# A change to a kernel

A Trainium2 kernel in raw Bass. Each change is traced through the code before it is run; then its result is given, and at the end why.

## The inputs

From the reference program:

~~~python
kernel_name = 'mk_gps_d2_gnn_r16_e8c618'
~~~

The reference program's inputs, by name, type and shape:

~~~text
x: float32 [3125, 256]
src: int32 [100000]
dst: int32 [100000]
edge_type_64: int32 [100000]
edge_weight: float32 [100000]
edge_weight_n2: float32 [100000]
L0_gnn_query_emb: float32 [256]
L0_gnn_Wq: float32 [256, 256]
L0_gnn_bq: float32 [256]
L0_gnn_Wk: float32 [256, 256]
L0_gnn_bk: float32 [256]
L0_gnn_Wv: float32 [256, 256]
L0_gnn_bv: float32 [256]
L0_gnn_rel_w: float32 [64, 64]
L0_gnn_Wo: float32 [256, 256]
L0_gnn_bo: float32 [256]
L0_gnn_gamma: float32 [256]
L0_gnn_beta: float32 [256]
L0_mix_Wq: float32 [4, 256, 256]
L0_mix_Wk: float32 [4, 256, 256]
L0_mix_Wv: float32 [4, 256, 256]
L0_mix_Wo: float32 [4, 256, 256]
L0_mix_bo: float32 [4, 256]
L0_mix_ln1_g: float32 [4, 256]
L0_mix_ln1_b: float32 [4, 256]
L0_mix_W1: float32 [4, 256, 1024]
L0_mix_b1: float32 [4, 1024]
L0_mix_W2: float32 [4, 1024, 256]
L0_mix_b2: float32 [4, 256]
L0_mix_ln2_g: float32 [4, 256]
L0_mix_ln2_b: float32 [4, 256]
L0_ffn_gate_w: float32 [256, 16]
L0_ffn_gate_b: float32 [16]
L0_ffn_w1: float32 [16, 256, 512]
L0_ffn_w2: float32 [16, 256, 512]
L0_ffn_w3: float32 [16, 512, 256]
L1_gnn_gamma: float32 [256]
L1_gnn_beta: float32 [256]
L1_gnn_W_in: float32 [256, 256]
L1_gnn_b_in: float32 [256]
L1_gnn_W_out: float32 [256, 256]
L1_gnn_b_out: float32 [256]
L1_gnn_W_x2i: float32 [512, 512]
L1_gnn_b_x2i: float32 [512]
L1_gnn_W_h2h: float32 [256, 512]
L1_mix_Wqkv: float32 [1536, 256]
L1_mix_Wout: float32 [256, 512]
L1_mix_bout: float32 [256]
L1_ffn_attention_mask: float32 [8, 1, 1, 256]
L1_ffn_wr: float32 [256, 1]
L1_ffn_br: float32 [1]
L1_ffn_w1: float32 [256, 1024]
L1_ffn_b1: float32 [1024]
L1_ffn_w2: float32 [1024, 256]
L1_ffn_b2: float32 [256]
~~~

## The kernel

This version passes the check below. Parts that the changes do not touch are left out, as marked.

~~~python
import struct
import concourse.bass as bass
from concourse import mybir
from contextlib import ExitStack
F32 = mybir.dt.float32
BF16 = mybir.dt.bfloat16
I32 = mybir.dt.int32
ALU = mybir.AluOpType
ACT = mybir.ActivationFunctionType
AX = mybir.AxisListType
ds = bass.ds
N = 3125
D = 256
P = 128
NT = -(-N // P)
# ... lines 16 to 23 left out
LAYERS = 4
SW = 1024
# ... lines 26 to 37 stand in the diff
TOP, LOW = SW.bit_length() - 1, P.bit_length() - 1
SORTING = (0, 1, 2)
SLOTS = (0, 2, 4, 6, 8, 10, 12, 14, 15)
RB = 220
SR = RB // 2
MT = 8
NP = NT * P
# ... lines 45 to 48 left out
HEADS, HD, NREL = 4, 64, 64
NX, HX, PICK = 16, 512, 2
# ... lines 51 to 54 left out
def need(eng, sem, value):
    if not isinstance(value, int) or value > 0:
        eng.wait_ge(sem, value)
# ... lines 58 to 60 left out
def tile(i, u, k, unroll, count):
    t, r = i * unroll + (u - k), (u - k) % unroll
    return not isinstance(t, int) or 0 <= t < count, t, r
# ... lines 64 to 66 left out
def at(t):
    return ds(t, 1)
class LinAtt:
# ... lines 70 to 74 left out
        sb = lambda name, shape, dt=F32: k.sb(c, "l_" + name, shape, dt)
# ... lines 76 to 83 left out
        self.KV, self.SQ = sb("KV", [P, 2, LI]), sb("SQ", [P, 2, LI])
# ... lines 85 to 117 left out
        for ch in range(2):
# ... lines 119 to 121 left out
    def first(self, T):
# ... lines 123 to 251 left out
        for ch in range(2):
# ... lines 253 to 255 left out
class Kernel:
# ... lines 257 to 260 left out
    def sb(self, ctx, name, shape, dt=F32):
        return ctx.enter_context(self.nc.sbuf_tensor(name, shape, dt))
    def pb(self, ctx, name, shape, dt=F32):
        return ctx.enter_context(self.nc.psum_tensor(name, shape, dt))
    def sem(self, name):
        s = self.sems.enter_context(self.nc.semaphore(name))
        self.live.append(s)
        return s
    def soft_sems(self, name, n):
        return [self.ctx.enter_context(self.nc.semaphore(f"{name}{i}")) for i in range(n)]
# ... lines 271 to 283 left out
        self.identf = identf = self.sb(c, "identf", [P, P])
# ... lines 285 to 288 left out
        self.eps = eps = self.sb(c, "eps", [P, 1])
# ... lines 290 to 312 left out
    def finish_stats(self, dve, st, mean, var, n):
        dve.tensor_tensor(mean, st[:, 0:n, 1], st[:, 0:n, 4], ALU.subtract)
        dve.tensor_tensor(var, st[:, 0:n, 2], st[:, 0:n, 5], ALU.add)
        dve.drain()
        dve.tensor_tensor(mean, mean, mean, ALU.mult)
        dve.tensor_scalar(var, var, 1.0 / D, None, ALU.mult)
        dve.drain()
        dve.scalar_tensor_tensor(out=var, in0=mean, scalar=0.25, in1=var, op0=ALU.mult, op1=ALU.add)
        dve.drain()
        dve.tensor_tensor(mean, st[:, 0:n, 1], st[:, 0:n, 4], ALU.add)
        dve.drain()
        return dve.tensor_scalar(mean, mean, 0.5, None, ALU.mult)
# ... lines 325 to 332 left out
    def open_up(self):
        nc, a, XN, RES = self.nc, self.a, self.XN, self.RES
# ... lines 335 to 339 left out
        s_cf, s_ct, s_cr, s_cd, s_park, s_rec = (n(f"q_{x}") for x in ("cf", "ct", "cr", "cd", "park", "rec"))
        HC, HL, HH = 28, 64, N // 64 + 1
        NB = EC // (2 * HC)
        K, SG, SP = self.KEYS, self.SG, self.SP
        with ExitStack() as c:
# ... lines 345 to 350 left out
            DI, SI, TI = sb("di", [P, EC], I32), sb("si", [P, EC], I32), sb("ti", [P, EC], I32)
# ... lines 352 to 648 left out
    def place_pairs(self, pool, count):
        for _ in range(count):
            if self.placed < EU:
                i = self.placed
                half = 0 if i < ALONE else i // 2 % 2
                if i == 0:
                    pool.wait_ge(self.s_zero[0], 16 * FILL)
                if half and self.landed[1] == 0:
                    pool.wait_ge(self.s_zero[1], 16 * FILL)
                if i % 2 == 0:
                    need(pool, self.s_sc[half], 16 * self.landed[half])
                pool.indirect_dma_start(self.pairs[half], bass.IndirectOffsetOnAxis(self.FARC[:, i:i + 1].bitcast(I32), 0),
                                        self.REC[:, i, 0:4].bitcast(F32), None, compute_op=ALU.add).then_inc(self.s_sc[half], 16)
                self.placed += 1
                self.landed[half] += 1
# ... lines 664 to 666 left out
    def fill(self, eng, first, end):
        rows = NP // FILL
        for b in range(first, end):
            table, done = self.pairs[b // FILL], self.s_zero[b // FILL]
            part = table[b % FILL * rows * NP:(b % FILL + 1) * rows * NP, :].rearrange("(p d) c -> p (d c)", p=P).rearrange("p (k z) -> p k z", z=NZ)
            eng.dma_start(part, self.ZERO[:, :].unsqueeze(1).to_broadcast([P, 2 * rows * NP // P // NZ, NZ])).then_inc(done, 16)
# ... lines 673 to 679 stand in the diff
        s_in, s_lin, s_st, s_sf, s_rt, s_half, s_re, s_th, s_tp = (self.sem(f"k_{x}") for x in ("in", "lin", "st", "sf", "rt", "half", "re", "th", "tp"))
        VB, DLC, NDR, blk, a = self.VB, self.DLC, self.NDR, self.blk, self.a
        with ExitStack() as c:
            W, bias, q01 = self.Wqkv, self.brow, self.cols[:, 0:2]
# ... lines 684 to 686 left out
            DI, SI, TI, YI = (sb(x, [P, SW], I32) for x in ("di", "si", "ti", "yi"))
            SIDX = sb("sidx", [P, SR, 2 * ROW])
# ... lines 689 to 701 left out
            with nc.Block() as block:
                @block.sync
# ... lines 704 to 709 stand in the diff
                    def step(i, u):
                        on, t, r = tile(i, u, 1, NU, NT)
                        if on:
                            sp.wait_ge(s_kv, t + 1)
                            sp.dma_start(self.kv_tab[ds(t * P, P), :].rearrange("p (j d) -> p j d", j=2), kv[:, r % 2, :, :]).then_inc(s_out[r % 2], 16)
                    steps(sp, NT, NU, 1, step)
                    sp.wait_ge(s_out[0], 16 * (NT - NT // 2))
                    sp.wait_ge(s_st, 32)
# ... lines 718 to 726 stand in the diff
                    dve.tensor_scalar(q01, q01, 0.1, None, ALU.mult).then_inc(s_q, 1)
# ... lines 728 to 736 left out
                    first = DI[:, :].rearrange("p (r j) -> p r j", j=ROW)[:, :, 0]
# ... lines 738 to 755 left out
                    def step(i, u):
# ... lines 757 to 779 left out
                        if u + i * NU == 16:
# ... lines 781 to 788 left out
                            for half in range(2):
                                part = slice(half * NREL, (half + 1) * NREL)
# ... lines 791 to 815 left out
                def _(pe):
                    pe.wait_ge(self.s_front, LOADED)
                    def step(i, u):
                        on, t, r = tile(i, u, 0, NU, NT)
                        if on:
                            need(pe, s_tt, t - 1)
                            pe.transpose(pt[r % 2][:, 0, :], XN[:, t, 0:P], self.identf[:, :])
                            pe.transpose(pt[r % 2][:, 1, :], XN[:, t, P:], self.identf[:, :]).then_inc(s_tr, 1)
# ... lines 824 to 853 left out
    def load_types(self, sp, q):
        h, t = q % AHEAD, q * HB2
        sp.dma_start(self.dlb[:, h, :, :], self.dl_tab[ds(t * P, HB2 * P)].partition_broadcast(P)).then_inc(self.s_bc[h], 16)
        sp.dma_start(self.tyb[:, h, :, :], self.ty_tab[ds(t * (ROW * P), HB2 * ROW * P)].partition_broadcast(P)).then_inc(self.s_bc[h], 16)
    def att_rows(self, keep):
        nc, a, QS = self.nc, self.a, self.QS
# ... lines 860 to 876 stand in the diff
            t1, S = sb("t1", [P, 2, ROW, D]), sb("S", [P, 2, 2, ROW + 1, HEADS])
            VW = sb("VW", [P, NV, ROW, HEADS, HD + 1])
# ... lines 879 to 884 stand in the diff
            with nc.Block() as block:
                @block.sync
                def _(sp):
                    def step(i, u):
                        on, t, r = tile(i, u, 0, UB, RB)
# ... lines 890 to 895 stand in the diff
                            sp.dma_start(self.row_tab[ds(t * P, P), :], arow[:, r % AU, :]).then_inc(s_out[r % AU], 16)
# ... lines 897 to 911 stand in the diff
                        dve.wait_ge(s_bc[g], 32 * (q // AHEAD + 1))
                        need(dve, s_q, HB2 * (q - NH + 1))
                        for w, here in enumerate((self.pcol, pc2)):
                            dve.tensor_scalar(ohT[:, h, w, :, :], dlb[:, g, :, :], here[:, :], None, ALU.is_equal)
# ... lines 916 to 921 stand in the diff
                        if q + 2 < RB // 2:
# ... lines 923 to 934 stand in the diff
                            for t in both:
                                dve.tensor_tensor(t1[:, t % 2, :, :], t1[:, t % 2, :, :], pq[t % NQ][:, 0:D].unsqueeze(1).to_broadcast([P, ROW, D]), ALU.mult).then_inc(s_k, 1)
# ... lines 937 to 942 left out
                            dve.tensor_tensor(x, x, self.VB[:, ds(2 * q * ROW, 2 * ROW)].rearrange("p (x j) -> p x j", x=2).unsqueeze(3).to_broadcast([P, 2, ROW, HEADS]), ALU.add)
                            dve.drain()
# ... lines 945 to 972 stand in the diff
                        on, t, r = tile(i, u, 0, UB, RB)
                        if on:
                            b, h, g = t % NQ, t // HB2 % NH, t % HB2
# ... lines 976 to 986 left out
                            last.then_inc(s_q, 1)
                        on, t, r = tile(i, u, 3, UB, RB)
                        if on:
                            pe.wait_ge(s_va, t + 1)
                            pe.wait_ge(s_vw, t + 1)
                            need(pe, s_ev, t - (NA - 1))
# ... lines 993 to 1076 stand in the diff
        MROW, ACC, NDR = self.MROW, self.ACC, self.NDR
        n = self.sem
        s_nd, s_ed, s_nb, s_mt, s_me, s_run, s_rt, s_rc, s_init, s_top, s_bt, s_dx, s_w = (n(f"n_{x}") for x in (
            "nd", "ed", "nb", "mt", "me", "run", "rt", "rc", "init", "top", "bt", "dx", "w"))
        s_oh, s_sc, s_pv, s_acc = (n(f"n_{x}") for x in ("oh", "sc", "pv", "acc"))
# ... lines 1082 to 1088 stand in the diff
            MT, SCN = sb("MT", [P, HEADS, NR]), sb("SCN", [P, 2, HEADS, NR])
            PEN, ends = sb("PEN", [P, 2, NR]), sb("ends", [P, 4, HEADS])
            edge, cin, run = sb("edge", [1, 2, P]), sb("cin", [HEADS, 4, P]), sb("run", [HEADS, 2, P + 2])
            init = sb("init", [P, 8])
            W = sb("W", [P, RB, HEADS])
            pt = [self.pb(c, f"n_pt{b}", [P, 512]) for b in range(2)]
# ... lines 1095 to 1113 stand in the diff
            dirs = (slice(None), slice(None, None, -1))
# ... lines 1115 to 1127 stand in the diff
                            need(sp, s_pv, t - UB)
# ... lines 1129 to 1135 stand in the diff
                def _(pool):
                    self.place_pairs(pool, NODES)
# ... lines 1138 to 1153 stand in the diff
                    dve.tensor_tensor(PEN[:, 0, 1:], NDR[:, 1:], NDR[:, 0:NR - 1], ALU.not_equal)
                    dve.tensor_tensor(PEN[:, 1, 0:NR - 1], NDR[:, 1:], NDR[:, 0:NR - 1], ALU.not_equal)
# ... lines 1156 to 1169 left out
                    dve.tensor_copy(ends[:, 0, :], SCN[:, 0, :, NR - 1])
                    dve.tensor_copy(ends[:, 1, :], SCN[:, 1, :, 0])
# ... lines 1172 to 1181 stand in the diff
                    for s in range(2):
                        last = dve.tensor_tensor_scan(run[:, s, 1:P + 1][:, dirs[s]], cin[:, 2 + s, dirs[s]], cin[:, s, dirs[s]], -BIG, ALU.add, ALU.max)
# ... lines 1184 to 1204 left out
                    def step(i, u):
# ... lines 1206 to 1208 left out
                        if on:
                            need(dve, s_pv, t - (UB - 1))
                            dve.tensor_scalar(oh[:, r % UB, :], self.iota_t[:, 0:P], self.DLC[:, at(t)], None, ALU.is_equal).then_inc(s_oh, 1)
                        on, t, r = tile(i, u, 2, 2 * UB, RB)
                        if on:
# ... lines 1214 to 1216 left out
                            for w in range(2):
                                into = ACC[:, ds(k, 2), :][:, w, :]
# ... lines 1219 to 1222 left out
                    steps(dve, RB, 2 * UB, 2, step)
                    for _ in tail:
# ... lines 1225 to 1233 stand in the diff
                    act.wait_ge(s_dx, 1)
                    act.activation(W[:, :, :], W[:, :, :], ACT.Exp).then_inc(s_w, 1)
# ... lines 1236 to 1252 left out
                def _(pe):
                    ident = self.identf
                    tail = self.tail_on_pe(pe)
# ... lines 1256 to 1298 left out
    def att_out(self):
        nc, a = self.nc, self.a
        ACC, XN, RES = self.ACC, self.XN, self.RES
# ... lines 1302 to 1307 left out
        with ExitStack() as c:
# ... lines 1309 to 1318 left out
            with nc.Block() as block:
                @block.sync
                def _(sp):
                    sp.dma_start(W[:, :, :], a["L0_gnn_Wo"].rearrange("(c p) f -> p c f", p=P)).then_inc(s_in, 16)
                    sp.dma_start(gamma[:, :], a["L0_gnn_gamma"].partition_broadcast(P)).then_inc(s_in, 16)
                    for g in range(NT // 5):
                        part = slice(g * 5, g * 5 + 5)
# ... lines 1326 to 1375 left out
                def _(act):
                    act.wait_ge(s_rd, 1)
                    def own(t):
# ... lines 1379 to 1429 left out
        for first, size, x in ((4, 2, "ln2_g"), (6, 2, "ln2_b"), (8, 8, "b1")):
# ... lines 1431 to 1433 left out
    def mix0(self):
        nc, a, H = self.nc, self.a, self.RES
        MH, MD, FF, FC, GT = 8, 32, 1024, 8, 5
        SCALE = MD ** -0.25
        NG, GH, NB = NT // GT, GT * P // 2, NT * 4 // 5
# ... lines 1439 to 1443 left out
        S = {x: n("m_" + x) for x in names}
        S0 = dict(zip(("pc0", "pc1", "pwf"), self.soft_sems("m_first", 3)))
        s = lambda x: S0[x] if x in S0 else S[x]
        with ExitStack() as c:
# ... lines 1448 to 1450 left out
            g1, b1, g2, b2, bf = (self.cols[:, x:x + k] for x, k in ((0, 2), (2, 2), (4, 2), (6, 2), (8, FC)))
            mean, rstd = sb("mean", [P, NT]), sb("rstd", [P, NT])
            row, rowT = sb("rows", [P, 2, D]), sb("rowT", [P, 2, 2, P])
            QK = sb("QK", [P, NT, 2 * D])
            VX = sb("VX", [P, NT, 2, P + 1])
# ... lines 1456 to 1459 left out
            flat = VX[:, :, :, :].rearrange("p t c n -> p (t c n)")
            W1 = flat[:, 0:2 * FF].rearrange("p (c f) -> p c f", c=2)
            W2 = flat[:, 2 * FF:2 * FF + FC * D].rearrange("p (c f) -> p c f", c=FC)
            G = QK[:, 0:10, :].rearrange("p t c -> p (t c)").rearrange("p (f n) -> p f n", f=FC)
            hT = QK[:, 10:15, :].rearrange("p t c -> p (t c)")[:, 0:2 * GT * P].rearrange("p (c n) -> p c n", c=2)
            frow = QK[:, 15:18, :].rearrange("p t c -> p (t c)")[:, 0:GT * D].rearrange("p (j d) -> p j d", j=GT)
# ... lines 1466 to 1476 left out
            for layer in range(LAYERS):
# ... lines 1478 to 1481 left out
                NF = len(front)
# ... lines 1483 to 1485 left out
                own = lambda m: m % 2 if m < NF else 0
                first = lambda g: NF + sum(back[:g])
# ... lines 1488 to 1511 left out
                def place_cells(dve, m):
                    found, sums = met[own(m)], self.REC[:, edges(m), 0:4].bitcast(F32)
# ... lines 1514 to 1673 left out
                                dve.tensor_scalar(frow[:, j, :], H[:, t, :], mean[:, t:t + 1], rstd[:, t:t + 1], ALU.subtract, ALU.mult).then_inc(s("frow"), 1)
# ... lines 1675 to 1690 left out
                                dve.tensor_tensor(H[:, t, :], H[:, t, :], py[j % 2], ALU.add).then_inc(s("fh"), 1)
# ... lines 1692 to 1911 left out
        act.activation(rstd, rstd, ACT.Sqrt, bias=self.eps[:, :]).then_inc(s_sd, 1)
# ... lines 1913 to 1919 left out
    def route(self, ctx, xs_tab):
        nc, a, XN = self.nc, self.a, self.XN
# ... lines 1922 to 1928 left out
        s_in, s_st, s_sd, s_xn, s_tr, s_tt, s_mm, s_lg, s_d, s_e, s_oh, s_pf, s_xt, s_one, s_id, s_io, s_park, s_meta = (n(f"r_{x}") for x in (
            "in", "st", "sd", "xn", "tr", "tt", "mm", "lg", "d", "e", "oh", "pf", "xt", "one", "id", "io", "park", "meta"))
        CW = 10
# ... lines 1932 to 2124 left out
    def experts(self, xs_tab, ys_tab):
# ... lines 2126 to 2129 left out
        XU, XR, YR, BACK = 4, 8, 4, 11
        s_out = [n(f"e_out{i}") for i in range(YR)]
# ... lines 2132 to 2255 left out
        nc, a, XN = self.nc, self.a, self.XN
        n = self.sem
        s_w, s_in, s_st, s_rt, s_xn, s_sum, s_cen, s_sqr, s_sq, s_var, s_sd, s_row, s_col, s_q, s_p, s_pr, s_g, s_ge, s_bz = (n(f"b_{x}") for x in (
            "w", "in", "st", "rt", "xn", "sum", "cen", "sqr", "sq", "var", "sd", "row", "col", "q", "p", "pr", "g", "ge", "bz"))
        s_park, s_land, s_all, s_ys = n("b_park"), n("b_land"), n("b_all"), [n(f"b_ys{g}") for g in range(NT // 5)]
# ... lines 2261 to 2415 left out
        first, second = (x[t * P * NP:(t + 1) * P * NP, :].rearrange("(p d) c -> p (d c)", p=P) for x in self.pairs)
# ... lines 2417 to 2429 left out
        nc, RES, XN = self.nc, self.RES, self.XN
        n = self.sem
        s_in, s_add, s_tr, s_ev, s_om, s_ao = (n(f"w_{x}") for x in ("in", "add", "tr", "ev", "om", "ao"))
        s_sum = self.s_sum
        NG = -(-NT // 2)
        NQ = NT // 2
# ... lines 2436 to 2530 left out
        nc, a, XN, RES, G = self.nc, self.a, self.XN, self.RES, self.G
# ... lines 2532 to 2534 left out
        s_res = [n(f"g_res{i}") for i in range(NT // CH)]
# ... lines 2536 to 2630 left out
        nc, a, XN, RES = self.nc, self.a, self.XN, self.RES
        FF, FC, GT = 1024, 8, 5
        NG, GH = NT // GT, GT * P // 2
# ... lines 2634 to 2636 left out
        s_tr, s_tt, s_u, s_gel, s_y, s_yr, s_yb, s_res, s_out = (n(f"f_{x}") for x in ("tr", "tt", "u", "gel", "y", "yr", "yb", "res", "out"))
# ... lines 2638 to 2649 left out
            ROW, HIT = sb("ROW", [P, NT * P]), sb("HIT", [P, NT * P])
# ... lines 2651 to 2812 left out
        self.kv_tab, self.row_tab = self.dram("kv_tab", [NP, 2 * D]), self.dram("row_tab", [RB * P, HEADS * (HD + 1)])
# ... lines 2814 to 2816 left out
        self.res_tab = self.dram("res_tab", [NP, D])
        self.stage(self.constants)
        self.XN = self.sb(self.ctx, "XN", [P, NT, D])
        self.RES, self.rst = self.sb(self.ctx, "RES", [P, NT, D]), self.sb(self.ctx, "rst", [P, NT, 6])
# ... lines 2821 to 2895 left out
~~~

## The check

Each version is built for the chip and then run in the instruction-level simulator with its race detector on. The run must end, and the outputs must be finite and agree with the reference within bounds. A version can fail by a data race, a semaphore race, a deadlock, NaN or inf, wrong values, a read of memory that it has not written, or a refusal by the build. The simulator fills memory that was never written with NaN and refuses most reads of bytes that still belong to an earlier tile. The race detector takes semaphore waits and drains, with what follows from them, as order. Queue order serves between TensorE's matmuls and transposes, except in the row-tile case below; on another engine it does not order a compute instruction's write after an earlier compute instruction's read, whatever the distance. It also counts as data races, when nothing orders them, two engines on one PSUM bank and 32-partition quadrant, reads included; two matmuls from different row tiles of one tiling mode into one bank and quadrant; and two Pool instructions in which different Q7 cores both read or both write the same 16 partitions, the cores being counted from each operand's start partition. A wait on an engine's compute instruction covers its earlier compute instructions. Most reads of SBUF or PSUM bytes last written under another tensor's name are refused, padding included.

## Change 1, to the kernel above

~~~diff
--- before.py
+++ after.py
@@ -26,12 +26,13 @@
 ROW = 4
 UB = 8
 HB2, AHEAD = 2, 2
-BESIDE = (28, 176, 172, 80)
+BESIDE = (28, 163, 170, 69)
 FRONTS = (tuple(range(4, NT, 2)), tuple(range(12, NT)), (5, 7, 9, 10, 11, 13, 15, 16, 17, 19, 21, 23, 24), tuple(t for t in range(4, NT) if t not in (10, 17)))
 BACKS = ((3, 3, 3, 3, 2), (3, 3, 3, 3, 2), (3, 3, 3, 3, 2), ())
 ALONE = 40
-NODES = 186
-LAST = 0
+FC, AHEADS, TAILS, KB = 8, 16, 3, 6
+NODES = 140
+LAST = 14
 NZ = 640
 FILL = 25
 EARLY = 11
@@ -673,7 +674,7 @@
     def project(self):
         nc, a, XN = self.nc, self.a, self.XN
         QS = self.QS
-        s_q = self.sem("p_q")
+        s_q, s_park = self.sem("p_q"), self.sem("p_park")
         s_tr, s_tt, s_mm = (self.sem(f"p_{x}") for x in ("tr", "tt", "mm"))
         s_kv, s_vq = self.sem("p_kv"), self.sem("p_vq")
         s_out = [self.sem(f"p_out{i}") for i in range(2)]
@@ -704,6 +705,7 @@
                 def _(sp):
                     for half in range(2):
                         sp.dma_start(relf[half * NREL:(half + 1) * NREL, :], a["L0_gnn_rel_w"]).then_inc(s_in, 16)
+                    sp.dma_start(self.res_tab.rearrange("(t p) d -> p t d", p=P), self.RES[:, :, :]).then_inc(s_park, 16)
                     sp.wait_ge(s_lin, 1)
                     sp.dma_start(self.ty_tab.rearrange("(p c) -> p c", p=P), YB[:, :]).then_inc(s_st, 16)
                     sp.dma_start(self.dl_tab.rearrange("(p c) -> p c", p=P), LB[:, :]).then_inc(s_st, 16)
@@ -718,9 +720,10 @@
                     for q in range(AHEAD):
                         self.load_types(sp, q)
                     sp.wait_ge(s_out[1], 16 * (NT // 2))
+                    sp.wait_ge(s_park, 16)
                 @block.gpsimd
                 def _(pool):
-                    self.place_pairs(pool, 50)
+                    self.place_pairs(pool, 46)
                 @block.vector
                 def _(dve):
                     dve.wait_ge(self.s_front, LOADED)
@@ -860,17 +863,24 @@
         n = self.sem
         MROW = self.MROW = self.sb(keep, "MROW", [P, RB, HEADS])
         s_oh, s_q, s_k, s_d, s_ex, s_va, s_vw, s_a, s_ev = (n(f"a_{x}") for x in ("oh", "q", "k", "d", "ex", "va", "vw", "a", "ev"))
-        AU, OWN = 4, 5
-        NQ, NA, NV, NH = 4, 4, 4, 3
+        AU = 4
+        NQ, NA, NV, NH = 4, 2, 4, 3
         s_bc = self.s_bc
-        s_got, s_out = self.soft_sems("a_got", UB), self.soft_sems("a_out", AU)
+        s_got, s_out = self.soft_sems("a_got", KB), self.soft_sems("a_out", AU)
         HV = 1
         with ExitStack() as c:
             sb = lambda name, shape, dt=F32: self.sb(c, "a_" + name, shape, dt)
             pb = lambda name, shape, dt=F32: self.pb(c, "a_" + name, shape, dt)
-            own = sb("KV", [P, OWN, ROW, 2 * D])
-            lent = self.XN[:, :, :].rearrange("p t d -> p (t d)")[:, 0:(UB - OWN) * ROW * 2 * D].rearrange("p (r j d) -> p r j d", j=ROW, d=2 * D)
-            KV = [own[:, r, :, :] for r in range(OWN)] + [lent[:, r, :, :] for r in range(UB - OWN)]
+            own = sb("KV", [P, KB - 1, ROW, 2 * D])
+            lent = self.RES[:, :, :].rearrange("p t d -> p (t d)")
+            KV = [own[:, r, :, :] for r in range(KB - 1)] + [lent[:, 0:2048].rearrange("p (j d) -> p j d", j=ROW)]
+            self.fG = lent[:, 2048:4096].rearrange("p (f n) -> p f n", f=FC)
+            self.fR = lent[:, 4096:6144].rearrange("p (r j d) -> p r j d", r=4, j=2)
+            self.s_fr = self.soft_sems("a_fr", 4)
+            s_back = n("a_fb")
+            self.tail_places()
+            self.tail_buffers(2, lambda x: n("a_f" + x))
+            s_wf, s_fst, s_fsd, s_fnm = (n(f"a_{x}") for x in ("wf", "fst", "fsd", "fnm"))
             rel3, relS, pc2, pc64, dlb, tyb = self.rel3, self.relS, self.pc2, self.pc64, self.dlb, self.tyb
             ohT = self.brow[:, :, :].rearrange("p j d -> p (j d)").bitcast(BF16).rearrange("p (h w g n) -> p h w g n", h=NH, w=2, g=HB2)
             otT = sb("otT", [P, NH, HB2, ROW * P], BF16)
@@ -879,6 +889,10 @@
             arow = self.Wqkv[:, :, :].rearrange("p c f -> p (c f)")[:, 0:AU * HEADS * (HD + 1)].rearrange("p (r d) -> p r d", r=AU)
             pq = [pb(f"pq{b}", [P, 512]) for b in range(NQ)]
             pa = [pb(f"pa{b}", [P, 512]) for b in range(NA)]
+            pf = [pb(f"pf{b}", [P, 512]) for b in range(2)]
+            self.fpt = [x[:, 0:D].rearrange("p (c n) -> p c n", c=2) for x in pf]
+            self.fy, self.fu = [x[:, D:] for x in pf], [pf[x % 2][:, x // 2 * D:(x // 2 + 1) * D] for x in range(4)]
+            FROM = 8
             rel = [x[:, D:D + ROW * HD].rearrange("p (j d) -> p j d", j=ROW) for x in pq]
             sums = [x[:, 0:HEADS * (HD + 1)] for x in pa]
             deep = [P, ROW, HEADS, HD]
@@ -890,6 +904,16 @@
                         if on and r % HB2 == 0 and t // HB2 >= AHEAD:
                             sp.wait_ge(s_oh, t // HB2 - AHEAD + 1)
                             self.load_types(sp, t // HB2)
+                        if on and t == 0:
+                            self.load_pair(sp, 0)
+                            self.tail_load(sp, s_wf)
+                        if on and t % 24 == 4 and 0 < t // 24 + 1 < AHEADS // 2:
+                            g = t // 24 + 1
+                            if g >= 4:
+                                sp.wait_ge(s_back, 16 * (g - 3))
+                            self.load_pair(sp, g)
+                        if on and t % 24 == 22 and 0 < t // 24 <= AHEADS // 2:
+                            self.store_pair(sp, t // 24 - 1, s_back)
                         on, t, r = tile(i, u, 10, UB, RB)
                         if on:
                             sp.wait_ge(s_ev, t + 1)
@@ -897,15 +921,18 @@
                     steps(sp, RB, UB, 10, step)
                     for r in range(AU):
                         sp.wait_ge(s_out[r], 16 * (RB // AU))
+                    sp.wait_ge(s_back, 16 * (AHEADS // 2))
                 @block.gpsimd
                 def _(pool):
                     for t in range(RB):
-                        need(pool, s_va, t - (UB - 1))
-                        need(pool, s_vw, t - (UB - 1))
+                        need(pool, s_va, t - (KB - 1))
+                        need(pool, s_vw, t - (KB - 1))
                         for j in range(ROW):
-                            pool.indirect_dma_start(KV[t % UB][:, j, :], None, self.kv_tab, bass.IndirectOffsetOnAxis(self.SIDX[:, t * ROW + j:t * ROW + j + 1], 0)).then_inc(s_got[t % UB], 16)
+                            pool.indirect_dma_start(KV[t % KB][:, j, :], None, self.kv_tab, bass.IndirectOffsetOnAxis(self.SIDX[:, t * ROW + j:t * ROW + j + 1], 0)).then_inc(s_got[t % KB], 16)
                 @block.vector
                 def _(dve):
+                    tail = self.pairs_on_dve(dve, s_wf)
+                    self.finish_stats(dve, self.rst, self.fmean, self.frstd, NT).then_inc(s_fst, 1)
                     dve.memset(S[:, :, :, ROW, :], LEAST)
                     def onehots(q):
                         g, h = q % AHEAD, q % NH
@@ -916,6 +943,10 @@
                         dve.tensor_scalar(otT[:, h, :, :], tyb[:, g, :, :], pc64[:, :], None, ALU.is_equal).then_inc(s_oh, 1)
                     onehots(0)
                     onehots(1)
+                    dve.wait_ge(s_fsd, 1)
+                    dve.reciprocal(self.frstd, self.frstd)
+                    dve.drain()
+                    dve.scalar_tensor_tensor(out=self.fneg, in0=self.fmean, scalar=-1.0, in1=self.frstd, op0=ALU.mult, op1=ALU.mult).then_inc(s_fnm, 1)
                     byhead = lambda x: x.rearrange("p j (h d) -> p j h d", h=HEADS)
                     for q in range(RB // 2 + 1):
                         on, s, both = q < RB // 2, q % 2, range(2 * q, 2 * q + 2)
@@ -923,12 +954,12 @@
                             onehots(q + 2)
                         for t in both if on else ():
                             dve.wait_ge(s_q, t + 1)
-                            dve.wait_ge(s_got[t % UB], 16 * ROW * (t // UB + 1))
-                            dve.tensor_tensor(byhead(t1[:, t % 2, :, :]), byhead(KV[t % UB][:, :, 0:D]), rel[t % NQ].unsqueeze(2).to_broadcast(deep), ALU.add)
+                            dve.wait_ge(s_got[t % KB], 16 * ROW * (t // KB + 1))
+                            dve.tensor_tensor(byhead(t1[:, t % 2, :, :]), byhead(KV[t % KB][:, :, 0:D]), rel[t % NQ].unsqueeze(2).to_broadcast(deep), ALU.add)
                         for t in range(2 * q - 2, 2 * q) if q else ():
                             v = t % NV
                             dve.wait_ge(s_ex, q)
-                            dve.tensor_tensor(VW[:, v, 0:HV, :, 0:HD], KV[t % UB][:, 0:HV, D:].rearrange("p j (h d) -> p j h d", h=HEADS),
+                            dve.tensor_tensor(VW[:, v, 0:HV, :, 0:HD], KV[t % KB][:, 0:HV, D:].rearrange("p j (h d) -> p j h d", h=HEADS),
                                               VW[:, v, 0:HV, :, HD:].to_broadcast([P, HV, HEADS, HD]), ALU.mult).then_inc(s_vw, 1)
                         if on:
                             dve.drain()
@@ -945,28 +976,43 @@
                             dve.tensor_reduce(top, S[:, s, :, :, :].rearrange("p x j h -> p x h j"), AX.X, ALU.max)
                             dve.drain()
                             dve.tensor_tensor(x, x, top.unsqueeze(2).to_broadcast([P, 2, ROW, HEADS]), ALU.subtract).then_inc(s_d, 1)
+                            for t in range(2 * q - 1, 2 * q + 1):
+                                if t >= FROM:
+                                    next(tail, None)
+                    for _ in tail:
+                        pass
                 @block.scalar
                 def _(act):
+                    tail = self.pairs_on_act(act, s_wf, s_fnm)
+                    act.wait_ge(s_fst, 1)
+                    act.activation(self.frstd, self.frstd, ACT.Sqrt, bias=self.eps[:, :]).then_inc(s_fsd, 1)
                     for q in range(RB // 2 + 1):
                         if q < RB // 2:
                             v = 2 * q % NV
                             act.wait_ge(s_d, q + 1)
                             need(act, s_a, 2 * q + 2 - NV)
                             act.activation(VW[:, v:v + 2, :, :, HD:].squeeze(4), S[:, q % 2, :, 0:ROW, :], ACT.Exp).then_inc(s_ex, 1)
+                        for e in range(2 * q - 2, 2 * q) if q else ():
+                            act.wait_ge(s_a, e + 1)
+                            need(act, s_out[e % AU], 16 * (e // AU))
+                            act.activation(arow[:, e % AU, :], sums[e % NA], ACT.Copy).then_inc(s_ev, 1)
+                        if q < RB // 2:
                             act.wait_ge(s_ex, q + 1)
                             for t in range(2 * q, 2 * q + 2):
                                 for j in range(HV, ROW):
                                     for h in range(HEADS):
-                                        last = act.activation(VW[:, t % NV, j, h, 0:HD], KV[t % UB][:, j, D + h * HD:D + (h + 1) * HD], ACT.Copy, scale=VW[:, t % NV, j, h, HD:])
+                                        last = act.activation(VW[:, t % NV, j, h, 0:HD], KV[t % KB][:, j, D + h * HD:D + (h + 1) * HD], ACT.Copy, scale=VW[:, t % NV, j, h, HD:])
                                 last.then_inc(s_va, 1)
-                        for e in range(2 * q - 2, 2 * q) if q else ():
-                            act.wait_ge(s_a, e + 1)
-                            need(act, s_out[e % AU], 16 * (e // AU))
-                            act.activation(arow[:, e % AU, :], sums[e % NA], ACT.Copy).then_inc(s_ev, 1)
+                            for t in range(2 * q - 1, 2 * q + 1):
+                                if t >= FROM:
+                                    next(tail, None)
+                    for _ in tail:
+                        pass
                 @block.tensor
                 def _(pe):
                     regs = [pe.alloc_register(f"a_blk{j}") for j in range(UB)]
                     at_blk = [None]
+                    tail = self.pairs_on_pe(pe, s_wf)
                     def step(i, u):
                         if u % UB == 0 and (not isinstance(i, int) or (i + u // UB) * UB < RB):
                             at_blk[0] = self.load_blocks(pe, regs, i + u // UB, 0)
@@ -993,84 +1039,192 @@
                             for e in range(ROW):
                                 last = pe.matmul(sums[t % NA], self.identf[:, :], VW[:, t % NV, e, :, :], start=e == 0, stop=e == ROW - 1)
                             last.then_inc(s_a, 1)
+                        on, t, r = tile(i, u, 0, UB, RB)
+                        if on and t >= FROM:
+                            next(tail, None)
                     steps(pe, RB, UB, 3, step)
-    def tail_rows(self, dve, g, j):
-        t = g * self.GT + j
-        need(dve, self.s_ftr, t - self.GT + 1)
-        dve.tensor_scalar(self.frow[:, j, :], self.RES[:, t, :], self.fmean[:, t:t + 1], self.frstd[:, t:t + 1], ALU.subtract, ALU.mult).then_inc(self.s_frow, 1)
-    def tail_bias(self, dve, g):
-        these = self.RES[:, g * self.GT:(g + 1) * self.GT, :]
-        dve.tensor_tensor(these, these, self.fbrow.unsqueeze(1).to_broadcast([P, self.GT, D]), ALU.add)
+                    for _ in tail:
+                        pass
+    def tail_places(self):
+        flat = self.XN[:, :, :].rearrange("p t d -> p (t d)")
+        self.fW1, self.fW2 = flat[:, 0:2048].rearrange("p (c f) -> p c f", c=2), flat[:, 2048:4096].rearrange("p (c f) -> p c f", c=FC)
+        self.fbrow, self.fcols, self.fbeta = flat[:, 4864:5120], flat[:, 5120:5132], flat[:, 5132:5388]
+        self.fmean, self.frstd, self.fneg = (flat[:, 5388 + k * NT:5388 + (k + 1) * NT] for k in range(3))
+        self.fspare = flat[:, 5463:5464]
+    def tail_buffers(self, GT, sem):
+        flat = self.XN[:, :, :].rearrange("p t d -> p (t d)")
+        self.fhT = flat[:, 4096:4096 + 2 * GT * P].rearrange("p (c n) -> p c n", c=2)
+        self.frow = flat[:, 5464:5464 + GT * D].rearrange("p (j d) -> p j d", j=GT)
+        self.s_frow, self.s_ftr, self.s_ftt, self.s_u, self.s_gel, self.s_fy, self.s_fh = (sem(x) for x in ("frow", "ftr", "ftt", "u", "gel", "fy", "fh"))
+    def tail_load(self, sp, done):
+        w = lambda x: self.a["L0_mix_" + x][at(LAYERS - 1), :].squeeze(0)
+        for first, size, x in ((0, 2, "ln2_g"), (2, 2, "ln2_b"), (4, 8, "b1")):
+            sp.dma_start(self.fcols[:, first:first + size], w(x).rearrange("(c p) -> p c", p=P)).then_inc(done, 16)
+        sp.dma_start(self.fbrow, w("b2").partition_broadcast(P)).then_inc(done, 16)
+        sp.dma_start(self.fbeta, self.a["L0_gnn_beta"].partition_broadcast(P)).then_inc(done, 16)
+        sp.dma_start(self.fW1, self.a["L0_mix_W1"][at(LAYERS - 1), :, :].squeeze(0).rearrange("(c p) f -> p c f", p=P)).then_inc(done, 16)
+        sp.dma_start(self.fW2, self.a["L0_mix_W2"][at(LAYERS - 1), :, :].squeeze(0).rearrange("(c p) f -> p c f", p=P)).then_inc(done, 16)
+    def tail_row(self, act, t, j, x):
+        act.activation(self.frow[:, j, :], x, ACT.Identity, scale=self.frstd[:, t:t + 1], bias=self.fneg[:, t:t + 1]).then_inc(self.s_frow, 1)
+    def tail_turn(self, act, v, j):
+        act.wait_ge(self.s_ftr, v + 1)
+        for ch in range(2):
+            last = act.activation(self.fhT[:, ch, j * P:(j + 1) * P], self.fpt[j % 2][:, ch, :], ACT.Identity, scale=self.fcols[:, ch:ch + 1], bias=self.fcols[:, 2 + ch:3 + ch])
+        last.then_inc(self.s_ftt, 1)
+    def tail_bias(self, dve, v, x):
+        dve.wait_ge(self.s_frow, v + 1)
+        dve.tensor_tensor(x, x, self.fbrow, ALU.add)
         dve.drain()
-    def tail_add(self, dve, t):
-        dve.wait_ge(self.s_fy, t + 1)
-        dve.tensor_tensor(self.RES[:, t, :], self.RES[:, t, :], self.fy[t % self.GT % 2], ALU.add).then_inc(self.s_fh, 1)
+    def tail_add(self, dve, v, x, j):
+        dve.wait_ge(self.s_fy, v + 1)
+        dve.tensor_tensor(x, x, self.fy[j % 2], ALU.add).then_inc(self.s_fh, 1)
+    def tail_transposes(self, pe, v, j):
+        pe.wait_ge(self.s_frow, v + 1)
+        pe.transpose(self.fpt[j % 2][:, 0, :], self.frow[:, j, 0:P], self.identf[:, :])
+        pe.transpose(self.fpt[j % 2][:, 1, :], self.frow[:, j, P:], self.identf[:, :]).then_inc(self.s_ftr, 1)
+    def tail_out(self, pe, j, part):
+        for f in range(part * FC // 2, (part + 1) * FC // 2):
+            last = pe.matmul(self.fy[j % 2], self.fG[:, f, j * P:(j + 1) * P], self.fW2[:, f, :], start=f == 0, stop=f == FC - 1)
+        if part:
+            last.then_inc(self.s_fy, 1)
+    def tail_up(self, pe, f, into):
+        for ch in range(2):
+            last = pe.matmul(into, self.fW1[:, ch, f * P:(f + 1) * P], self.fhT[:, ch, :], start=ch == 0, stop=ch == 1)
+        last.then_inc(self.s_u, 1)
+    def load_pair(self, sp, g):
+        sp.dma_start(self.fR[:, g % 4, :, :], self.res_tab.rearrange("(t p) d -> p t d", p=P)[:, 2 * g:2 * g + 2, :]).then_inc(self.s_fr[g % 4], 16)
+    def store_pair(self, sp, g, done):
+        sp.wait_ge(self.s_fh, 2 * g + 2)
+        sp.dma_start(self.res_tab.rearrange("(t p) d -> p t d", p=P)[:, 2 * g:2 * g + 2, :], self.fR[:, g % 4, :, :]).then_inc(done, 16)
+    def pairs_on_dve(self, dve, s_wf):
+        dve.wait_ge(s_wf, 16 * 7)
+        dve.tensor_tensor(self.fbrow, self.fbrow, self.fbeta, ALU.add)
+        dve.drain()
+        for g in range(AHEADS // 2 + 1):
+            v = 2 * g - 2
+            yield
+            yield
+            if g:
+                self.tail_bias(dve, v, self.fR[:, v // 2 % 4, 0, :])
+            yield
+            yield
+            if g:
+                self.tail_bias(dve, v + 1, self.fR[:, v // 2 % 4, 1, :])
+            yield
+            if g:
+                self.tail_add(dve, v, self.fR[:, v // 2 % 4, 0, :], 0)
+            yield
+            if g:
+                self.tail_add(dve, v + 1, self.fR[:, v // 2 % 4, 1, :], 1)
+            for _ in range(2 + FC + 8 if g < AHEADS // 2 else 0):
+                yield
+    def pairs_on_act(self, act, s_wf, s_fnm):
+        act.wait_ge(s_wf, 16 * 7)
+        act.wait_ge(s_fnm, 1)
+        act.wait_ge(self.s_fr[0], 16)
+        for j in range(2):
+            self.tail_row(act, j, j, self.fR[:, 0, j, :])
+        for g in range(AHEADS // 2):
+            need(act, self.s_u, g * FC)
+            for j in range(2):
+                self.tail_turn(act, 2 * g + j, j)
+                yield
+            for _ in range(6):
+                yield
+            need(act, self.s_fy, 2 * g)
+            for x in range(FC):
+                if x < 2 and 2 * g + 2 < AHEADS:
+                    if x == 0:
+                        act.wait_ge(self.s_fr[(g + 1) % 4], 16 * ((g + 1) // 4 + 1))
+                    self.tail_row(act, 2 * g + 2 + x, x, self.fR[:, (g + 1) % 4, x, :])
+                if x % 4 == 3:
+                    for f in range(x - 3, x + 1):
+                        act.wait_ge(self.s_u, g * FC + f + 1)
+                        act.activation(self.fG[:, f, :], self.fu[f % 4], ACT.Gelu, bias=self.fcols[:, 4 + f:5 + f]).then_inc(self.s_gel, 1)
+                    act.activation(self.fspare, self.eps[:, :], ACT.Exp)
+                yield
+                for _ in range(4 if x % 4 == 3 else 0):
+                    yield
+    def pairs_on_pe(self, pe, s_wf):
+        pe.wait_ge(s_wf, 16 * 7)
+        for g in range(AHEADS // 2 + 1):
+            need(pe, self.s_gel, g * FC)
+            for j in range(2):
+                if g < AHEADS // 2:
+                    self.tail_transposes(pe, 2 * g + j, j)
+                yield
+            for j in range(2):
+                for part in range(2):
+                    if g:
+                        self.tail_out(pe, j, part)
+                    yield
+            if g < AHEADS // 2:
+                yield
+                yield
+                pe.wait_ge(self.s_ftt, 2 * g + 2)
+                for x in range(FC):
+                    if x == 2:
+                        need(pe, self.s_fh, 2 * g)
+                    need(pe, self.s_gel, g * FC + x - 3)
+                    self.tail_up(pe, x, self.fu[x % 4])
+                    yield
+                    for _ in range(4 if x % 4 == 3 else 0):
+                        yield
     def tail_on_dve(self, dve):
-        GT, NG = self.GT, NT // self.GT
+        GT, NG = TAILS, (NT - AHEADS) // TAILS
         for g in range(NG + 1):
             for j in range(GT if g < NG else 0):
                 yield
             for j in range(GT if g else 0):
+                v = (g - 1) * GT + j
+                self.tail_bias(dve, v, self.RES[:, AHEADS + v, :])
                 if j:
-                    self.tail_add(dve, (g - 1) * GT + j - 1)
+                    self.tail_add(dve, v - 1, self.RES[:, AHEADS + v - 1, :], j - 1)
                 yield
                 yield
             if g:
-                self.tail_add(dve, g * GT - 1)
-            for x in range(2 * self.FC if g < NG else 0):
-                if g + 1 < NG:
-                    if 2 <= x < 2 + GT:
-                        self.tail_rows(dve, g + 1, x - 2)
-                    if x == 2 + GT:
-                        dve.drain()
-                        self.tail_bias(dve, g + 1)
+                self.tail_add(dve, g * GT - 1, self.RES[:, AHEADS + g * GT - 1, :], GT - 1)
+            for x in range(FC if g < NG else 0):
                 yield
     def tail_on_act(self, act):
-        GT, NG, GH = self.GT, NT // self.GT, self.GT * P // 2
+        GT, NG = TAILS, (NT - AHEADS) // TAILS
+        act.wait_ge(self.s_res, 16)
+        for j in range(GT):
+            self.tail_row(act, AHEADS + j, j, self.RES[:, AHEADS + j, :])
         for g in range(NG):
-            need(act, self.s_u, g * (2 * self.FC))
+            need(act, self.s_u, g * FC)
             for j in range(GT):
-                act.wait_ge(self.s_ftr, g * GT + j + 1)
-                for ch in range(2):
-                    last = act.activation(self.fhT[:, ch, j * P:(j + 1) * P], self.fpt[j % 2][:, ch, :], ACT.Identity, scale=self.fcols[:, ch:ch + 1], bias=self.fcols[:, 2 + ch:3 + ch])
-                last.then_inc(self.s_ftt, 1)
+                self.tail_turn(act, g * GT + j, j)
                 yield
             for _ in range(2 * GT if g else 0):
                 yield
             need(act, self.s_fy, g * GT)
-            for x in range(2 * self.FC):
-                act.wait_ge(self.s_u, g * (2 * self.FC) + x + 1)
-                act.activation(self.fG[:, x // 2, x % 2 * GH:(x % 2 + 1) * GH], self.fu[x % 2], ACT.Gelu, bias=self.fcols[:, 4 + x // 2:5 + x // 2]).then_inc(self.s_gel, 1)
+            for f in range(FC):
+                if 2 <= f < 2 + GT and g + 1 < NG:
+                    self.tail_row(act, AHEADS + (g + 1) * GT + f - 2, f - 2, self.RES[:, AHEADS + (g + 1) * GT + f - 2, :])
+                act.wait_ge(self.s_u, g * FC + f + 1)
+                act.activation(self.fG[:, f, :], self.fu[f % 2], ACT.Gelu, bias=self.fcols[:, 4 + f:5 + f]).then_inc(self.s_gel, 1)
                 yield
     def tail_on_pe(self, pe):
-        GT, NG, GH, FC = self.GT, NT // self.GT, self.GT * P // 2, self.FC
-        pe.wait_ge(self.s_wf, 16 * 7)
+        GT, NG = TAILS, (NT - AHEADS) // TAILS
         for g in range(NG + 1):
             for j in range(GT if g < NG else 0):
-                t = g * GT + j
-                pe.wait_ge(self.s_frow, t + 1)
-                need(pe, self.s_ftt, t - 1 if j else t)
-                pe.transpose(self.fpt[j % 2][:, 0, :], self.frow[:, j, 0:P], self.identf[:, :])
-                pe.transpose(self.fpt[j % 2][:, 1, :], self.frow[:, j, P:], self.identf[:, :]).then_inc(self.s_ftr, 1)
+                v = g * GT + j
+                need(pe, self.s_ftt, v - 1 if j else v)
+                self.tail_transposes(pe, v, j)
                 yield
-            need(pe, self.s_gel, g * (2 * FC))
+            need(pe, self.s_gel, g * FC)
             for j in range(GT if g else 0):
-                t = (g - 1) * GT + j
-                need(pe, self.s_fh, t - 1 if j else t)
-                for f in range(FC):
-                    last = pe.matmul(self.fy[j % 2], self.fG[:, f, j * P:(j + 1) * P], self.fW2[:, f, :], start=f == 0, stop=f == FC - 1)
-                    if f == FC // 2 - 1:
-                        yield
-                last.then_inc(self.s_fy, 1)
-                yield
+                v = (g - 1) * GT + j
+                need(pe, self.s_fh, v - 1 if j else v)
+                for part in range(2):
+                    self.tail_out(pe, j, part)
+                    yield
             if g < NG:
                 pe.wait_ge(self.s_ftt, (g + 1) * GT)
-                for x in range(2 * FC):
-                    need(pe, self.s_gel, g * (2 * FC) + x - 1)
-                    for ch in range(2):
-                        last = pe.matmul(self.fu[x % 2], self.fW1[:, ch, x // 2 * P:(x // 2 + 1) * P], self.fhT[:, ch, x % 2 * GH:(x % 2 + 1) * GH],
-                                         start=ch == 0, stop=ch == 1)
-                    last.then_inc(self.s_u, 1)
+                for f in range(FC):
+                    need(pe, self.s_gel, g * FC + f - 1)
+                    self.tail_up(pe, f, self.fu[f % 2])
                     yield
     def att_nodes(self):
         nc = self.nc
@@ -1082,7 +1236,7 @@
         s_xn = n("n_xn")
         s_ld = [n(f"n_ld{i}") for i in range(2)]
         HW = HEADS * (HD + 1)
-        NR, PACE, LEAD = SW // ROW, 62, 4
+        NR, PACE, LEAD = SW // ROW, 15, 4
         with ExitStack() as c:
             sb = lambda name, shape, dt=F32: self.sb(c, "n_" + name, shape, dt)
             AR, oh = sb("AR", [P, 2, UB, HW]), sb("oh", [P, UB, P])
@@ -1095,19 +1249,11 @@
             pe2 = self.pb(c, "n_pe", [P, 512])
             edges = self.pb(c, "n_prow", [P, 512])
             prow = edges[0:HEADS, :]
-            self.FC, self.GT = 8, 5
-            GH = self.GT * P // 2
-            self.fmean, self.frstd = sb("fmean", [P, NT]), sb("frstd", [P, NT])
-            flat = self.XN[:, :, :].rearrange("p t d -> p (t d)")
-            self.fW1, self.fW2 = flat[:, 0:2048].rearrange("p (c f) -> p c f", c=2), flat[:, 2048:4096].rearrange("p (c f) -> p c f", c=self.FC)
-            self.fhT = flat[:, 4096:5376].rearrange("p (c n) -> p c n", c=2)
-            self.fbrow, self.fcols, fbeta = flat[:, 5376:5632], flat[:, 5632:5644], flat[:, 5644:5900]
-            self.fG, self.frow = sb("fG", [P, self.FC, self.GT * P]), sb("frow", [P, self.GT, D])
+            self.tail_buffers(TAILS, lambda x: n("n_" + x))
+            self.fG, self.s_res = sb("fG", [P, FC, TAILS * P]), n("n_res")
             self.fpt = [self.pb(c, f"n_fpt{b}", [P, 512])[:, 0:D].rearrange("p (c n) -> p c n", c=2) for b in range(2)]
             self.fy = [pe2[:, 0:D], edges[:, 0:D]]
-            self.fu = [self.pb(c, f"n_fu{b}", [P, 512])[:, 0:GH] for b in range(2)]
-            self.s_wf, self.s_frow, self.s_ftr, self.s_ftt, self.s_u, self.s_gel, self.s_fy, self.s_fh, s_fst, s_fsd = (n(f"n_{x}") for x in (
-                "wf", "frow", "ftr", "ftt", "u", "gel", "fy", "fh", "fst", "fsd"))
+            self.fu = [self.pb(c, f"n_fu{b}", [P, 512])[:, 0:TAILS * P] for b in range(2)]
             BEGUN = (5, 9, 12, 15, 26)
             more = lambda t: (t + 1) * PACE // 100 - t * PACE // 100
             pv = [pt[0][:, 0:HW], pt[1][:, 0:HW]]
@@ -1115,13 +1261,7 @@
             with nc.Block() as block:
                 @block.sync
                 def _(sp):
-                    w = lambda x: self.a["L0_mix_" + x][at(LAYERS - 1), :].squeeze(0)
-                    for first, size, x in ((0, 2, "ln2_g"), (2, 2, "ln2_b"), (4, 8, "b1")):
-                        sp.dma_start(self.fcols[:, first:first + size], w(x).rearrange("(c p) -> p c", p=P)).then_inc(self.s_wf, 16)
-                    sp.dma_start(self.fbrow, w("b2").partition_broadcast(P)).then_inc(self.s_wf, 16)
-                    sp.dma_start(fbeta, self.a["L0_gnn_beta"].partition_broadcast(P)).then_inc(self.s_wf, 16)
-                    sp.dma_start(self.fW1, self.a["L0_mix_W1"][at(LAYERS - 1), :, :].squeeze(0).rearrange("(c p) f -> p c f", p=P)).then_inc(self.s_wf, 16)
-                    sp.dma_start(self.fW2, self.a["L0_mix_W2"][at(LAYERS - 1), :, :].squeeze(0).rearrange("(c p) f -> p c f", p=P)).then_inc(self.s_wf, 16)
+                    sp.dma_start(self.RES[:, :, :], self.res_tab.rearrange("(t p) d -> p t d", p=P)).then_inc(self.s_res, 16)
                     def step(i, u):
                         on, t, r = tile(i, u, 0, 2 * UB, RB)
                         if on and r % UB == 0:
@@ -1129,7 +1269,7 @@
                             k = min(UB, RB - t)
                             sp.dma_start(AR[:, r // UB, 0:k, :], self.row_tab[ds(t * P, k * P), :].rearrange("(t p) d -> p t d", p=P)).then_inc(s_ld[r // UB], 16)
                     steps(sp, RB, 2 * UB, 0, step)
-                    sp.wait_ge(self.s_fy, NT)
+                    sp.wait_ge(self.s_fh, NT - AHEADS)
                     sp.dma_start(self.XN[:, :, :], self.xn_tab.rearrange("(t p) d -> p t d", p=P)).then_inc(s_xn, 16)
                     sp.wait_ge(s_xn, 16)
                 @block.gpsimd
@@ -1138,16 +1278,10 @@
                 @block.vector
                 def _(dve):
                     tail = self.tail_on_dve(dve)
-                    self.finish_stats(dve, self.rst, self.fmean[:, :], self.frstd[:, :], NT).then_inc(s_fst, 1)
                     dve.memset(ACC[:, :, :], 0.0)
                     dve.memset(MT[:, :, :], LEAST)
                     dve.memset(edge[:, :, :], -1.0)
                     dve.memset(run[:, :, :], -BIG)
-                    dve.wait_ge(s_fsd, 1)
-                    dve.reciprocal(self.frstd[:, :], self.frstd[:, :])
-                    dve.drain()
-                    for j in range(self.GT):
-                        self.tail_rows(dve, 0, j)
                     dve.wait_ge(s_ed, 1)
                     dve.tensor_copy(edge[:, 0, 1:], prow[0:1, 0:P - 1])
                     dve.tensor_copy(edge[:, 1, 0:P - 1], prow[0:1, P + 1:2 * P]).then_inc(s_nb, 1)
@@ -1172,10 +1306,6 @@
                     dve.tensor_copy(ends[:, 2:4, 1:], ends[:, 2:4, 0:1].to_broadcast([P, 2, HEADS - 1]))
                     dve.drain()
                     dve.sem_inc(s_run, 1)
-                    dve.wait_ge(self.s_wf, 16 * 7)
-                    dve.tensor_tensor(self.fbrow, self.fbrow, fbeta, ALU.add)
-                    dve.drain()
-                    self.tail_bias(dve, 0)
                     dve.wait_ge(s_rt, 1)
                     dve.tensor_copy(cin[:, :, :], prow[:, :].rearrange("h (j n) -> h j n", j=4))
                     dve.drain()
@@ -1225,9 +1355,6 @@
                         pass
                 @block.scalar
                 def _(act):
-                    act.wait_ge(s_fst, 1)
-                    act.activation(self.frstd[:, :], self.frstd[:, :], ACT.Sqrt, bias=self.eps[:, :]).then_inc(s_fsd, 1)
-                    act.wait_ge(self.s_wf, 16 * 7)
                     tail = self.tail_on_act(act)
                     for _ in range(BEGUN[3]):
                         next(tail)
~~~

### Trace

1. The hunks in order.
   - Constants: `BESIDE`, `NODES = 140`, `LAST = 14`, new `FC, AHEADS, TAILS, KB = 8, 16, 3, 6`.
   - `project`: `s_park`; `RES` is copied to `res_tab`; `place_pairs` count 46.
   - `att_rows` buffers: `NA` 4 to 2; `KV` has 5 own slots plus one in `RES`; `fG` and `fR` lie in `RES`; weights, `fmean`, `frstd`, `fneg`, `fhT`, `frow` lie in `XN`; two new PSUM tiles `pf`; `FROM = 8`.
   - `att_rows` sync: `load_pair`, `tail_load`, `store_pair`, `s_back`. Pool: slots modulo `KB`.
   - `att_rows` vector, scalar, tensor: a generator `tail` is advanced beside the main work; on scalar the `s_ev` loop moves before the `s_va` work.
   - Helpers: `tail_*`, `pairs_on_*`, and `tail_on_*` regrouped by `TAILS`.
   - `att_nodes`: buffers, `PACE` 15, reload of `RES`, statistics and weight loads removed.

2. Parking `RES`. The sync engine issues `sp.dma_start(self.res_tab..., self.RES...)` with `s_park` +16 and ends its block on `sp.wait_ge(s_park, 16)`. The full count of 16 means that all data has landed, by the Trainium skill's DMA page. The gathers and `fG` overwrite `RES` only in the following stage. The copy closes on that wait.

3. PSUM and element ranges. `pq` takes 4 tiles of 2 KiB, `pa` 2 and `pf` 2: 8 banks in all, the exact capacity. `lent` is 25*256 = 6400 elements; 0:2048, 2048:4096 and 4096:6144 fit. In `XN`, `fhT` with GT=2 ends at 4608, before `fbrow` at 4864; with GT=3 it ends at 4864 exactly. `fneg` ends at 5463, `fspare` is 5463, and `frow` with 3 rows ends at 5464+768 = 6232. No overlap.

4. Gather slots. Pool waits `s_va` and `s_vw` at `t - 5` before refilling slot `t % 6`. For t=6 that is 1, so row 0 has been consumed by both engines. DVE waits `s_got[t % KB]` at `64 * (t // 6 + 1)`. The K half of row 0 is read by DVE before its `s_vw` increment, on the same engine. This closes on the two `need` lines.

5. Statistics. DVE runs `finish_stats(...)`, `s_fst` +1; ACT waits `s_fst`, takes the Sqrt, `s_fsd` +1; DVE waits `s_fsd`, takes the reciprocal, drains, writes `fneg`, `s_fnm` +1. These ACT lines stand in the block function itself, so they run at once. `rst` belongs to the kernel for its whole life. Closed.

6. `NA = 2` and the moved `s_ev` loop. PE step u does the q work for t=u, then sums for t=u-3, waiting `s_va`, `s_vw` and `s_ev >= t - 1`. Sums 2q-1 run at step 2q+2 and need `s_ev` 2q-2, given by ACT iteration q-1. ACT iteration q waits `s_a` up to 2q, which is that step. DVE iteration q gives `s_vw` 2q after waiting `s_q` 2q+2 and `s_ex` q. The main pipeline alone makes progress.

7. The cost of that order for the tail: ACT iteration q reaches its `next(tail, None)` only after `act.wait_ge(s_a, e + 1)` for e = 2q-2 and 2q-1, so only after PE has executed the sums of row 2q-1, in PE step 2q+2. PE advances its own tail at the end of step t. Hence the ACT slots 2q-1 and 2q come after the PE tail of step 2q+1. PE's slot at an even step T may rely only on ACT slots up to T-2. Does each PE wait keep that distance?

8. Steady groups. In group g, PE's period is 24: transposes at offsets 0 and 1, outs at 2 to 5, ups at 8 to 11 and 16 to 19. ACT turns at offsets 0 and 1, has rows for the next group at 8 and 9, GELUs at 11 and 19. PE offset 8 waits `s_ftt` 2g+2, from ACT offset 1: distance 7. PE offset 16 waits `s_gel` 8g+1, from ACT offset 11: distance 5. PE offset 0 of the next group waits the GELUs at 19: distance 5. `s_fh` 2g at PE offset 10 comes from DVE offset 6. All close.

9. Group 0 lacks a preceding group to prepare its rows. They come from the preamble of `pairs_on_act`: `for j in range(2): self.tail_row(act, j, j, ...)`. That function contains `yield`, so `tail = self.pairs_on_act(act, s_wf, s_fnm)` emits nothing; the preamble is emitted by the first `next`. In the scalar loop `for t in range(2 * q - 1, 2 * q + 1): if t >= FROM` first holds at q=4 with t=8.

10. The first trip by hand. ACT at q=4 does the Exp, then e=6: `act.wait_ge(s_a, 7)`, then e=7: `act.wait_ge(s_a, 8)`. Only afterwards come `s_va` for rows 8 and 9 and the preamble with `s_frow`.
    PE at u=8 does the q work of row 8, then sums of row 5, leaving `s_a` at 6. Then `on and t >= FROM` holds with t=8, and `next(tail)` emits `pe.wait_ge(s_wf, 112)`, `need(pe, self.s_gel, 0)` (nothing), and `tail_transposes(pe, 0, 0)`, which begins `pe.wait_ge(self.s_frow, 1)`.

11. Can anything else raise `s_frow`? In this block its only increment is in `tail_row`, called only from `pairs_on_act` here; the semaphore is the new `a_ffrow` from `tail_buffers(2, ...)`. Can `s_a` reach 7 otherwise? Its increment is `last.then_inc(s_a, 1)` after row 6's sums, at PE step 9, behind the blocked wait on the same queue. So PE waits on ACT's rows, ACT waits on PE's row 6. Nothing breaks the cycle.

12. Does PE truly get to step 8? Sums 5 need `s_va` 6 and `s_vw` 6: ACT iteration 2 and DVE iteration 3, both free of tail work. `s_ev` 4 comes from ACT iteration 2. `s_wf` is loaded by sync at t=0, seven transfers of 16. So PE arrives and stops. The body of `steps` is left out; the delays 0 and 3 in `tile` and `t >= FROM` on a number give the order used.

13. Remaining places, briefly. `store_pair` waits `s_fh` 2g+2 before storing, and `load_pair` of g>=4 waits `s_back` 16*(g-3) before reuse; those stages lie after the stall. `att_nodes` has 9 remaining rows in 3 groups of 3, also later. The sums over `BESIDE`, `NODES` and `LAST` rest on left-out lines.

14. Weighing. The buffers, the parking copy and the statistics chain are ordered. The start of the pair tail is not: the PE transposes at step 8 need rows which ACT emits only after PE's step 10. This is certain on every schedule and comes before any pair is stored. The forecast is a run that stops with PE on `s_frow` and ACT on `s_a`.

Verdict before the run: it deadlocks (chance of passing: 7 in 100).

### Result

The version deadlocked.

~~~text
DeadlockException: Deadlock detected!
simulate(): machine quiescent with 9 timeline(s) still parked — deadlock:
  Core 0: ACT waits for DVE, DVE waits for PE, PE waits for ACT.
  The program has branches, so an instruction said to be still to come may never run.
  Core 0: ACT is stuck at I-23725 (EventSemaphore, just before kernel.py:994): a_d (Sem210) is 4 and must be >= 5. DVE I-20578 (TensorTensor, kernel.py:978) would add 1, but comes 15 instructions after I-20560, where DVE is stuck; 105 more instructions would add to it.
  Core 0: DVE is stuck at I-20560 (EventSemaphore, just before kernel.py:958): a_q (Sem208) is 9 and must be >= 10. PE I-28156 (Matmult, kernel.py:1032) would add 1, but comes 21 instructions after I-28104, where PE is stuck; 210 more instructions would add to it.
  Core 0: PE is stuck at I-28104 (Matmult, kernel.py:1083): a_ffrow (Sem231) is 0 and must be >= 1. ACT I-23761 (Activation, kernel.py:1068) would add 1, but comes 31 instructions after I-23725, where ACT is stuck; 15 more instructions would add to it.
  Core 0: PL is stuck at I-17511 (RegisterMove, just before kernel.py:931): a_vw (Sem213) is 6 and must be >= 7. DVE I-20563 (TensorTensor, kernel.py:962) would add 1, but comes 2 instructions after I-20560, where DVE is stuck; 213 more instructions would add to it.
  Core 0: SP is stuck at I-16589 (DMACopy, kernel.py:920): a_ev (Sem215) is 6 and must be >= 7. ACT I-23729 (Activation, kernel.py:998) would add 1, but comes 3 instructions after I-23725, where ACT is stuck; 213 more inst
~~~

## Trying a fix

Steps 9 to 11 found it: PE waits `a_ffrow` 1, DVE `a_q` 10, ACT `a_d` 5, one wait before step 10's `s_a`. The first rows must precede ACT's loop. The patch also orders `pf` bank reuse and counts every issued store in `s_back`.

~~~diff
--- before.py
+++ after.py
@@ -911,5 +911,5 @@
                             g = t // 24 + 1
                             if g >= 4:
-                                sp.wait_ge(s_back, 16 * (g - 3))
+                                sp.wait_ge(s_back, 16 * (g - 2))
                             self.load_pair(sp, g)
                         if on and t % 24 == 22 and 0 < t // 24 <= AHEADS // 2:
@@ -987,4 +987,9 @@
                     act.wait_ge(s_fst, 1)
                     act.activation(self.frstd, self.frstd, ACT.Sqrt, bias=self.eps[:, :]).then_inc(s_fsd, 1)
+                    act.wait_ge(s_wf, 16 * 7)
+                    act.wait_ge(s_fnm, 1)
+                    act.wait_ge(self.s_fr[0], 16)
+                    for j in range(2):
+                        self.tail_row(act, j, j, self.fR[:, 0, j, :])
                     for q in range(RB // 2 + 1):
                         if q < RB // 2:
@@ -1120,9 +1125,4 @@
                 yield
     def pairs_on_act(self, act, s_wf, s_fnm):
-        act.wait_ge(s_wf, 16 * 7)
-        act.wait_ge(s_fnm, 1)
-        act.wait_ge(self.s_fr[0], 16)
-        for j in range(2):
-            self.tail_row(act, j, j, self.fR[:, 0, j, :])
         for g in range(AHEADS // 2):
             need(act, self.s_u, g * FC)
@@ -1157,4 +1157,5 @@
                 for part in range(2):
                     if g:
+                        pe.wait_ge(self.s_ftt, min(2 * g + j + 1, AHEADS))
                         self.tail_out(pe, j, part)
                     yield
@@ -1164,7 +1165,7 @@
                 pe.wait_ge(self.s_ftt, 2 * g + 2)
                 for x in range(FC):
-                    if x == 2:
+                    if x == 0:
                         need(pe, self.s_fh, 2 * g)
-                    need(pe, self.s_gel, g * FC + x - 3)
+                    need(pe, self.s_gel, g * FC + x // 4 * 4)
                     self.tail_up(pe, x, self.fu[x % 4])
                     yield
~~~

ACT now makes both first rows from SP's early loads and DVE's statistics, before PE step 8. Added `s_ftt`, earlier `s_fh` and grouped `s_gel` waits separate accesses to halves of one `pf` bank; each producer lies at least two slots back. At `load_pair` of g, g-2 stores are issued, so the new count is exact. The chief risks are the unchanged `BEGUN` counts beside three-row groups, whose uses are left out, and the lower placement counts. Chance of passing: 66 in 100.

The patched version failed with a data race.

~~~text
RaceCondition: Single-core race (core 0)
WRITE(n_edge) without proper synchronization with prior op WRITE(n_edge) which is DVE instruction #4036, but this WRITE is only synchronized with DVE instructions through #4033.
Prior Instruction I-41937 : DVE Memset out=[dt.float32@n_edge_set:[[256, 1], [1, 256]]] mode=Const constant=3212836864 
Current Instruction I-41940 : DVE TensorCopy wait:S[n_ed]>=1 out=[dt.float32@n_edge_set+1:[[256, 1], [1, 127]]] in=[dt.float32@n_prow_set:[[512, 1], [1, 127]]] 
~~~

### A second try, on top of the first

The run got past the first fault: no deadlock, and a race in `att_nodes` that it hid now shows. DVE's `memset` of `edge`, instruction 4036, and the `tensor_copy` from `prow` write the same bytes, while DVE is synchronized only through 4033. `wait_ge(s_ed, 1)` supplies no later order. Before the change, the `dve.drain()` after the `reciprocal` stood between them; the change removed it with the statistics. A drain after the four memsets restores that order for all four buffers. The unchanged `BEGUN` has a kindred slip: with five rows, slot 26 ended just before the first `tail_out` (5 + 16 + 5). With three rows that place is 3 + 8 + 3 = 14, so count 15 likely starts an output into `pe2` while that bank still serves the prologue.

~~~diff
--- before.py
+++ after.py
@@ -1256,5 +1256,5 @@
             self.fy = [pe2[:, 0:D], edges[:, 0:D]]
             self.fu = [self.pb(c, f"n_fu{b}", [P, 512])[:, 0:TAILS * P] for b in range(2)]
-            BEGUN = (5, 9, 12, 15, 26)
+            BEGUN = (5, 9, 12, 14, 14)
             more = lambda t: (t + 1) * PACE // 100 - t * PACE // 100
             pv = [pt[0][:, 0:HW], pt[1][:, 0:HW]]
@@ -1284,4 +1284,5 @@
                     dve.memset(edge[:, :, :], -1.0)
                     dve.memset(run[:, :, :], -BIG)
+                    dve.drain()
                     dve.wait_ge(s_ed, 1)
                     dve.tensor_copy(edge[:, 0, 1:], prow[0:1, 0:P - 1])
~~~

The drain orders all four memsets before the copies, as the removed one did. Fourteen slots end after the second group's transposes and turns, so no output enters `pe2` or `edges` before the main steps. The uses of `BEGUN`, `LEAD` and `more` are partly left out, so an engine that starts from another count could still wait in a circle, and the lower placement counts remain untested. Chance of passing: 62 in 100.

The patched version passed the check.

The run confirms that the two patches together suffice in the simulator; the patched version was not run on a chip. It cures both faults. No run tested the `pf` waits, the `s_back` count or `BEGUN` alone, and `BEGUN` guesses at left-out uses. The wait for four GELUs before x=4 is one more than the bank of `fu[0]` and `fu[2]` needs. "One wait before step 10's `s_a`" is false: `need(act, s_a, 2 * q + 2 - NV)` also lies between.

## Why change 1 failed

A generator emits nothing before its first `next`, and whatever feeds another engine's first slot must stand ahead of every wait that needs work which that engine does behind that slot. The rule comes from the code. Before the change `for j in range(self.GT): self.tail_rows(dve, 0, j)` stood in DVE's block function of `att_nodes`, so the first rows were issued at once, outside any generator.

The second fault is one of order on a single engine. The check does not take DVE's queue order as order between two writes of the same bytes; a drain, or a wait that follows from the earlier write, must stand between them. The drain removed with the statistics had also served the `memset` lines above it.

A chip would hang on the first fault too; the Trainium skill's hang page lists unsatisfiable semaphore waits as a cause.

The trace in hindsight. The forecast was right; step 9 decided it by finding the first rows inside the lazy generator. Step 10 is false at "ACT at q=4 does the Exp": ACT stops before it. Step 6 had already set down DVE's need for `s_q` 2q+2. Step 11's "ACT waits on PE's row 6" and step 14's "ACT on `s_a`" fail likewise, since that wait is never reached. DVE is missing from the trace's cycle.

Step 8 missed unordered accesses to one bank: at x=4 PE waits only for `s_gel` 8g+1 while ACT may still read `fu[2]`, in the bank of `fu[0]`, and at x=0 PE may write beside DVE's read of `fy[0]`. At offset 2 PE may also write `fy[0]` while ACT still reads `fpt[0]` in the same bank. So step 8's "All close" and step 14's claim that the buffers are ordered are false. None of these bank accesses was run alone.

Step 1 lists the statistics as removed from `att_nodes`, but no step asked what their drain had ordered; the first try's run showed that. The result bears out step 12's reliance on the left-out `steps`.

To carry over. When work for several engines is moved into generators advanced beside a main loop, find the first `next` on each engine and check that whatever feeds another engine's first slot is issued before any wait that needs work which that other engine does behind that slot. When code is removed, check what else its drains and waits had ordered.
